# Slot placement and turn-based semaphore counts for the per-head normalisation groups in the attention phase

A Trainium2 kernel in raw Bass, reviewed for correctness before it was run.

## The reference

~~~python
import numpy as np
import jax
import jax.numpy as jnp
def _softmax(x, axis=-1):
    return jax.nn.softmax(x, axis=axis)
def _gelu(x):
    return jax.nn.gelu(x, approximate=True)
def _silu(x):
    return jax.nn.silu(x)
def _sigmoid(x):
    return jax.nn.sigmoid(x)
def _layernorm(x, axis=-1, eps=1e-05):
    m = jnp.mean(x, axis=axis, keepdims=True)
    v = jnp.var(x, axis=axis, keepdims=True)
    return (x - m) / jnp.sqrt(v + eps)
def _scatter_add(tgt, idx, src, axis=0):
    return tgt.at[idx].add(src)
def _segment_sum(src, seg, n):
    return jax.ops.segment_sum(src, seg, n)
kernel_name = 'mk_vit_tower_cls_d1_tok_img1024_r4_d35e48'
def setup_inputs(seed: int=0):
    np.random.seed(seed)
    _w = jnp.asarray
    def _rec_inputs():
        import jax
        import jax.numpy as jnp
        _rk = jax.random.key(seed)
        x = -7.10856e-05 + 0.999911 * jax.random.normal(jax.random.fold_in(_rk, 1), (4, 512, 256, 4), jnp.float32)
        cls_tok = 0.02 * jax.random.normal(jax.random.fold_in(_rk, 5), (1, 1, 256), jnp.float32)
        return (x, cls_tok)
    x, cls_tok = _rec_inputs()
    def _L0_tok_setup():
        import jax, jax.numpy as jnp
        import numpy as np
        B, S, D, E = (8, 512, 256, 4)
        DE = 512
        key = jax.random.key(seed)
        k1, k2, k3, k4 = jax.random.split(key, 4)
        scale = 1.0 / np.sqrt(D)
        return {'expert_id': 0, 'freq_features': jax.random.normal(k1, (B, S, D, E), dtype=jnp.float32), 'W0': jax.random.normal(k2, (DE, D), dtype=jnp.float32) * scale, 'W1': jax.random.normal(k3, (DE, D), dtype=jnp.float32) * scale, 'Wo': jax.random.normal(k4, (D, DE), dtype=jnp.float32) * (1.0 / np.sqrt(DE))}
    _L0_tok_all = _L0_tok_setup()
    _L0_tok_in = {k: v for k, v in _L0_tok_all.items() if k in ('W0', 'W1', 'Wo')}
    del _L0_tok_all
    def _L0_attn_setup():
        import jax, jax.numpy as jnp
        import numpy as np
        import math
        N_EMBD = 256
        N_HEAD = 16
        HEAD_SIZE = N_EMBD // N_HEAD
        LAYER_IDX = 2
        LAMBDA_INIT = 0.8 - 0.6 * math.exp(-0.3 * (LAYER_IDX - 1))
        LN_EPS = 1e-05
        B, T = (4, 256)
        key = jax.random.key(seed)
        ks = jax.random.split(key, 11)
        s = 0.02
        return {'x': jax.random.normal(ks[0], (B, T, N_EMBD), dtype=jnp.float32), 'Wq1': jax.random.normal(ks[1], (N_EMBD, N_EMBD), dtype=jnp.float32) * s, 'Wq2': jax.random.normal(ks[2], (N_EMBD, N_EMBD), dtype=jnp.float32) * s, 'Wk1': jax.random.normal(ks[3], (N_EMBD, N_EMBD), dtype=jnp.float32) * s, 'Wk2': jax.random.normal(ks[4], (N_EMBD, N_EMBD), dtype=jnp.float32) * s, 'Wv': jax.random.normal(ks[5], (N_EMBD, 2 * N_EMBD), dtype=jnp.float32) * s, 'Wc': jax.random.normal(ks[6], (2 * N_EMBD, N_EMBD), dtype=jnp.float32) * s, 'lq1': jax.random.normal(ks[7], (N_HEAD, HEAD_SIZE), dtype=jnp.float32) * 0.1, 'lk1': jax.random.normal(ks[8], (N_HEAD, HEAD_SIZE), dtype=jnp.float32) * 0.1, 'lq2': jax.random.normal(ks[9], (N_HEAD, HEAD_SIZE), dtype=jnp.float32) * 0.1, 'lk2': jax.random.normal(ks[10], (N_HEAD, HEAD_SIZE), dtype=jnp.float32) * 0.1}
    _L0_attn_all = _L0_attn_setup()
    _L0_attn_in = {k: v for k, v in _L0_attn_all.items() if k in ('Wq1', 'Wq2', 'Wk1', 'Wk2', 'Wv', 'Wc', 'lq1', 'lk1', 'lq2', 'lk2')}
    del _L0_attn_all
    def _L0_ffn_setup():
        import jax, jax.numpy as jnp
        import numpy as np
        H = 256
        E = 64
        K = 8
        G = 8
        TOPK_GROUP = 4
        I_MOE = 128
        I_SHARED = 512
        SCALE = 2.5
        def relu2(x):
            return jnp.square(jax.nn.relu(x))
        def _route(xf, router_w, correction_bias):
            T = xf.shape[0]
            logits = xf @ router_w.T
            scores = jax.nn.sigmoid(logits)
            sfc = scores + correction_bias[None, :]
            grp = sfc.reshape(T, G, E // G)
            top2, _ = jax.lax.top_k(grp, 2)
            group_scores = top2.sum(-1)
            _, gidx = jax.lax.top_k(group_scores, TOPK_GROUP)
            gmask = jnp.zeros((T, G), sfc.dtype).at[jnp.arange(T)[:, None], gidx].set(1.0)
            emask = jnp.repeat(gmask, E // G, axis=1)
            masked = jnp.where(emask > 0, sfc, 0.0)
            _, tidx = jax.lax.top_k(masked, K)
            tw = jnp.take_along_axis(scores, tidx, axis=1)
            tw = tw / (tw.sum(-1, keepdims=True) + 1e-20)
            return (tidx, tw * SCALE)
        key = jax.random.key(seed)
        ks = jax.random.split(key, 7)
        x = jax.random.normal(ks[0], (2, 256, H), dtype=jnp.float32)
        router_w = jax.random.normal(ks[1], (E, H), dtype=jnp.float32) * 0.02
        correction_bias = jax.random.normal(ks[2], (E,), dtype=jnp.float32) * 0.01
        up_w = jax.random.normal(ks[3], (E, H, I_MOE), dtype=jnp.float32) * 0.02
        down_w = jax.random.normal(ks[4], (E, I_MOE, H), dtype=jnp.float32) * 0.02
        shared_up_w = jax.random.normal(ks[5], (H, I_SHARED), dtype=jnp.float32) * 0.02
        shared_down_w = jax.random.normal(ks[6], (I_SHARED, H), dtype=jnp.float32) * 0.02
        return {'x': x, 'router_w': router_w, 'correction_bias': correction_bias, 'up_w': up_w, 'down_w': down_w, 'shared_up_w': shared_up_w, 'shared_down_w': shared_down_w}
    _L0_ffn_all = _L0_ffn_setup()
    _L0_ffn_in = {k: v for k, v in _L0_ffn_all.items() if k in ('router_w', 'correction_bias', 'up_w', 'down_w', 'shared_up_w', 'shared_down_w')}
    del _L0_ffn_all
    return {'x': x, 'cls_tok': cls_tok, 'L0_tok_W0': _L0_tok_in['W0'], 'L0_tok_W1': _L0_tok_in['W1'], 'L0_tok_Wo': _L0_tok_in['Wo'], 'L0_attn_Wq1': _L0_attn_in['Wq1'], 'L0_attn_Wq2': _L0_attn_in['Wq2'], 'L0_attn_Wk1': _L0_attn_in['Wk1'], 'L0_attn_Wk2': _L0_attn_in['Wk2'], 'L0_attn_Wv': _L0_attn_in['Wv'], 'L0_attn_Wc': _L0_attn_in['Wc'], 'L0_attn_lq1': _L0_attn_in['lq1'], 'L0_attn_lk1': _L0_attn_in['lk1'], 'L0_attn_lq2': _L0_attn_in['lq2'], 'L0_attn_lk2': _L0_attn_in['lk2'], 'L0_ffn_router_w': _L0_ffn_in['router_w'], 'L0_ffn_correction_bias': _L0_ffn_in['correction_bias'], 'L0_ffn_up_w': _L0_ffn_in['up_w'], 'L0_ffn_down_w': _L0_ffn_in['down_w'], 'L0_ffn_shared_up_w': _L0_ffn_in['shared_up_w'], 'L0_ffn_shared_down_w': _L0_ffn_in['shared_down_w']}
def reference(x, cls_tok, L0_tok_W0, L0_tok_W1, L0_tok_Wo, L0_attn_Wq1, L0_attn_Wq2, L0_attn_Wk1, L0_attn_Wk2, L0_attn_Wv, L0_attn_Wc, L0_attn_lq1, L0_attn_lk1, L0_attn_lq2, L0_attn_lk2, L0_ffn_router_w, L0_ffn_correction_bias, L0_ffn_up_w, L0_ffn_down_w, L0_ffn_shared_up_w, L0_ffn_shared_down_w):
    import jax
    import jax.numpy as jnp
    def _L0_tok_ref(expert_id, freq_features, W0, W1, Wo):
        import jax, jax.numpy as jnp
        import numpy as np
        B, S, D, E = (8, 512, 256, 4)
        DE = 512
        x = freq_features[:, :, :, expert_id]
        gate = jax.nn.relu(jnp.einsum('bsd,ed->bse', x, W0))
        up = jnp.einsum('bsd,ed->bse', x, W1)
        hidden = gate * up
        out = jnp.einsum('bse,de->bsd', hidden, Wo)
        return out
    def _L0_attn_ref(x, Wq1, Wq2, Wk1, Wk2, Wv, Wc, lq1, lk1, lq2, lk2):
        import jax, jax.numpy as jnp
        import numpy as np
        import math
        N_EMBD = 256
        N_HEAD = 16
        HEAD_SIZE = N_EMBD // N_HEAD
        LAYER_IDX = 2
        LAMBDA_INIT = 0.8 - 0.6 * math.exp(-0.3 * (LAYER_IDX - 1))
        LN_EPS = 1e-05
        B, T = (4, 256)
        Bx, Tx, C = x.shape
        H, hs = (N_HEAD, HEAD_SIZE)
        scale = 1.0 / math.sqrt(hs)
        q1 = (x @ Wq1).reshape(Bx, Tx, H, hs)
        q2 = (x @ Wq2).reshape(Bx, Tx, H, hs)
        k1 = (x @ Wk1).reshape(Bx, Tx, H, hs)
        k2 = (x @ Wk2).reshape(Bx, Tx, H, hs)
        v = (x @ Wv).reshape(Bx, Tx, H, 2 * hs)
        att1 = jnp.einsum('bqhd,bkhd->bhqk', q1, k1) * scale
        att2 = jnp.einsum('bqhd,bkhd->bhqk', q2, k2) * scale
        causal = jnp.tril(jnp.ones((Tx, Tx), dtype=bool))
        neg_inf = jnp.float32(-jnp.inf)
        att1 = jnp.where(causal, att1, neg_inf)
        att2 = jnp.where(causal, att2, neg_inf)
        a1 = jax.nn.softmax(att1, axis=-1)
        a2 = jax.nn.softmax(att2, axis=-1)
        lam1 = jnp.exp(jnp.sum(lq1 * lk1, axis=-1))
        lam2 = jnp.exp(jnp.sum(lq2 * lk2, axis=-1))
        lam_full = lam1 - lam2 + LAMBDA_INIT
        att = a1 - lam_full[None, :, None, None] * a2
        y = jnp.einsum('bhqk,bkhd->bqhd', att, v)
        mu = jnp.mean(y, axis=-1, keepdims=True)
        var = jnp.mean(jnp.square(y - mu), axis=-1, keepdims=True)
        y = (y - mu) / jnp.sqrt(var + LN_EPS)
        y = y * (1.0 - LAMBDA_INIT)
        y = y.reshape(Bx, Tx, 2 * C)
        return y @ Wc
    def _L0_ffn_ref(x, router_w, correction_bias, up_w, down_w, shared_up_w, shared_down_w):
        import jax, jax.numpy as jnp
        import numpy as np
        H = 256
        E = 64
        K = 8
        G = 8
        TOPK_GROUP = 4
        I_MOE = 128
        I_SHARED = 512
        SCALE = 2.5
        def relu2(x):
            return jnp.square(jax.nn.relu(x))
        def _route(xf, router_w, correction_bias):
            T = xf.shape[0]
            logits = xf @ router_w.T
            scores = jax.nn.sigmoid(logits)
            sfc = scores + correction_bias[None, :]
            grp = sfc.reshape(T, G, E // G)
            top2, _ = jax.lax.top_k(grp, 2)
            group_scores = top2.sum(-1)
            _, gidx = jax.lax.top_k(group_scores, TOPK_GROUP)
            gmask = jnp.zeros((T, G), sfc.dtype).at[jnp.arange(T)[:, None], gidx].set(1.0)
            emask = jnp.repeat(gmask, E // G, axis=1)
            masked = jnp.where(emask > 0, sfc, 0.0)
            _, tidx = jax.lax.top_k(masked, K)
            tw = jnp.take_along_axis(scores, tidx, axis=1)
            tw = tw / (tw.sum(-1, keepdims=True) + 1e-20)
            return (tidx, tw * SCALE)
        B, S, Hd = x.shape
        xf = x.reshape(-1, Hd)
        T = xf.shape[0]
        tidx, tw = _route(xf.astype(jnp.float32), router_w, correction_bias)
        combine = jnp.zeros((T, E), xf.dtype).at[jnp.arange(T)[:, None], tidx].add(tw.astype(xf.dtype))
        def body(acc, ew):
            wu, wd, c = ew
            return (acc + c[:, None] * (relu2(xf @ wu) @ wd), None)
        routed, _ = jax.lax.scan(body, jnp.zeros_like(xf), (up_w, down_w, combine.T))
        shared = relu2(xf @ shared_up_w) @ shared_down_w
        return (routed + shared).reshape(B, S, Hd)
    h = _L0_tok_ref(0, x, L0_tok_W0, L0_tok_W1, L0_tok_Wo)
    h = jnp.concatenate([jnp.broadcast_to(cls_tok, (h.shape[0], 1, h.shape[2])), h], axis=1)
    h = h + _L0_attn_ref(_layernorm(h, axis=-1), L0_attn_Wq1, L0_attn_Wq2, L0_attn_Wk1, L0_attn_Wk2, L0_attn_Wv, L0_attn_Wc, L0_attn_lq1, L0_attn_lk1, L0_attn_lq2, L0_attn_lk2)
    h = h + _L0_ffn_ref(_layernorm(h, axis=-1), L0_ffn_router_w, L0_ffn_correction_bias, L0_ffn_up_w, L0_ffn_down_w, L0_ffn_shared_up_w, L0_ffn_shared_down_w)
    return h
_drawn_inputs = setup_inputs
def setup_inputs(seed=0):
    import zlib
    import numpy as np
    out = dict(_drawn_inputs(seed))
    spreads = {}
    factors = {'L0_attn_lq1': 7.348,
     'L0_attn_lk1': 6.875,
     'L0_attn_lq2': 7.63,
     'L0_attn_lk2': 7.619,
     'L0_ffn_correction_bias': 4.652}
    for name, (base, spread) in spreads.items():
        noise = np.random.default_rng([zlib.crc32(name.encode()), seed]).standard_normal(out[name].shape)
        drawn = base * np.exp(spread * noise) if base else spread * noise
        out[name] = jnp.asarray(drawn.astype(out[name].dtype))
    for name, factor in factors.items():
        out[name] = (out[name] * factor).astype(out[name].dtype)
    return out
~~~

## The kernel before

This version failed with a data race:

~~~text
RaceCondition: Single-core race (core 0)
WRITE(yrs) without proper synchronization with prior op WRITE(yrs) which is DVE instruction #218, but this WRITE is only synchronized with DVE instructions through #215.
Prior Instruction I-2515 : DVE TensorScalarPtr wait:S[yrs_sb]>=1 out=[dt.float32@yrs_set:[[16, 1], [1, 16]]] in=[dt.float32@yrs_set:[[16, 1], [1, 16]], 0.6444909324090307] op0=AluOpType.mult reverse0=False op1=AluOpType.bypass reverse1=False apply_transpose=False is_tensor_scalar_addr=False is_scalar_tensor_tensor=False is_tensor_tensor_scan=False negate_second_output=False  update:S[yrs_scaled]++1
Current Instruction I-198 :  PL TensorTensor wait:S[yvar_sb]>=2 out=[dt.float32@yrs_set:[[16, 128], [1, 16]]] in=[dt.float32@ysum_set+16:[[32, 128], [1, 16]], dt.float32@neg_half_set:[[16, 128], [1, 16]]] op=AluOpType.pow  update:S[yrs_sb]++1
~~~

Parts that the change does not touch are left out, as marked.

~~~python
from contextlib import ExitStack
import math
import concourse.bass as bass
from concourse import mybir
ALU = mybir.AluOpType
ACT = mybir.ActivationFunctionType
F32 = mybir.dt.float32
BF16 = mybir.dt.bfloat16
F32R = mybir.dt.float32r
AX_X = mybir.AxisListType.X
LN_EPS = 1e-05
LAMBDA_INIT = 0.8 - 0.6 * math.exp(-0.3 * (2 - 1))
ROUTE_SCALE = 2.5
MASKED = -1.0e30
def wait(eng, sem, value):
    if not (isinstance(value, int) and value <= 0):
        eng.wait_ge(sem, value)
def vit_layer(nc, x, cls_tok, W0, W1, Wo, Wq1, Wq2, Wk1, Wk2, Wv, Wc, lq1, lk1, lq2, lk2,
              router_w, correction_bias, up_w, down_w, shared_up_w, shared_down_w, out):
    B, S, D, E = x.shape
    P = 128
    T = S + 1
    DC = D // P
    DE = W0.shape[0]
    EC = DE // P
    H = lq1.shape[0]
    HS = lq1.shape[1]
    VD = 2 * HS
    HG = P // (2 * HS)
    NG = H // HG
    XT = S // P
    NQ = S // P
    NR = NQ + 1
    rn = [P] * NQ + [T - S]
    N = B * T
    NT = -(-N // P)
    tn = [min(P, N - P * t) for t in range(NT)]
    NX = up_w.shape[0]
    I = up_w.shape[2]
    NS = shared_up_w.shape[1] // I
    NE = NX + NS
    G = 8
    GE = NX // G
    TOPG = 4
    NU = 5
    u0 = [2 * (N * u // (2 * NU)) for u in range(NU + 1)]
    NP = -(-NT // 2)
    upto = [min(u for u in range(NU) if u0[u + 1] >= min(P * (t + 1), N)) for t in range(NT)]
    h_dram = nc.dram_tensor("h_scratch", [N, D], F32, kind="Internal").ap()
    o_dram = nc.dram_tensor("o_scratch", [N, D], F32, kind="Internal").ap()
    out_rows = out.rearrange("b t d -> (b t) d")
    with ExitStack() as ctx:
        def sb(name, shape, dt=F32):
            return ctx.enter_context(nc.sbuf_tensor(name, shape, dt))
        def sem(name):
            return ctx.enter_context(nc.semaphore(name))
        ps = ctx.enter_context(nc.psum_tensor("ps", [P, 8, 512], F32))
        TC = 3 * HS
        ident = sb("ident", [P, P])
        identb = sb("identb", [P, P], BF16)
        causal = sb("causal", [P, P], BF16)
        sel = sb("sel", [P, 2, 2, HG, P], F32R)
        which = sb("which", [P, HG, 2])
        blk = sb("blk", [P, NG, TC])
        qblk = sb("qblk", [P, 2, NG * TC + P - TC], F32R)
# ... lines 66 to 68 left out
        cls_row = sb("cls_row", [1, D])
        neg_half = sb("neg_half", [P, HG * NQ])
        eps = sb("eps", [P, NR])
        unused = sb("unused", [P, 1])
# ... lines 73 to 105 left out
        att_t = sb("att_t", [P, po[NQ]])
        yraw = sb("yraw", [P, HG * NQ, VD])
        ytail = sb("ytail", [1, H, VD])
        y = sb("y", [P, HG * NQ, VD])
        ysum = sb("ysum", [P, 2, HG * NQ])
        ysq = sb("ysq", [P, HG * NQ, VD])
        yrs = sb("yrs", [P, HG * NQ])
        yn = sb("yn", [P, NR, H * VD])
        yt = sb("yt", [P, 2, H * VD // P, P])
# ... lines 115 to 124 left out
        names = """consts_in wtok_in wattn_in x_in pool_const dve_const setup lam_exp wt_ps wt_even wt_odd
# ... lines 126 to 128 left out
            s_ps max_sb exp_sb coef_sb att_sb att_ps attt_even attt_odd pv_ps y_sb
            nstep yc_sb ysq_sb yvar_sb yrs_sb yrs_scaled yn_sb yt_ps yt_sb pc_ps pc_sb h_out o_out""".split()
        sems = {n: sem(n) for n in names}
        (consts_in, wtok_in, wattn_in, x_in, pool_const, dve_const, setup, lam_exp, wt_ps, wt_even, wt_odd,
# ... lines 133 to 135 left out
         s_ps, max_sb, exp_sb, coef_sb, att_sb, att_ps, attt_even, attt_odd, pv_ps, y_sb,
         nstep, yc_sb, ysq_sb, yvar_sb, yrs_sb, yrs_scaled, yn_sb, yt_ps, yt_sb, pc_ps, pc_sb, h_out, o_out
         ) = (sems[n] for n in names)
        TP = 4
        YB = 6
        BG = 7
        SLOTS = H * NQ
        GU = 2 * EC
        NN = NG + 1
        L_ATT, L_TURN, L_PV = NQ, NQ + 1, NQ + 3
        last_slot = SLOTS - 1 + L_PV
        TAIL_SLOT = SLOTS + NQ - 1
        PACE = 0.9
        NORM_Y = 3
# ... lines 150 to 167 left out
        def schedule(first, last):
            at = [[] for _ in range(2 * (last_slot + 1))]
            for n in range(1, H):
                at[2 * (NQ * n - 3) + 1].append(("rp", 2 * n, 0))
                at[2 * (NQ * n - 2)].append(("rp", 2 * n + 1, 0))
            free = [2 * sl + half for sl in range(TAIL_SLOT) for half in range(2)
                    if (sl % NQ, half) in ((0, 0), (0, 1), (1, 0), (2, 1), (3, 0)) and (sl < SLOTS or half == 1)]
            todo = [("v", i, 0, 4, 0) for i in range(NQ)]
            todo += [(kind, i, -1, {"yt": 1, "pc": 4}[kind], 2 * NORM_Y) for kind, i in projection_pieces]
            todo += [("v", NQ, 0, 4, 0), ("tt", 0, 0, 2, 0), ("tv", 0, 0, 10, 0), ("ty", 0, 0, 2, 0)]
            todo += [(kind, i, 1, {"x": 1, "gu": 4, "to": 4, "xh": 1, "qkt": 15}[kind], 0)
                     for kind, i in token_pieces()]
            todo += [("qk", j, 1, 4, 2 * (NQ * (HG * (j // 2 + 1) - 1) - 1)) for j in range(2 * NG)]
            total = sum(job[3] for job in todo)
            done = 0
            stats_from = 0
            for kind, i, t, share, first_half in todo:
                if kind == "xh":
                    first_half = stats_from + 2 * NQ
                pace = PACE * 2 * TAIL_SLOT * done / total
                k = min(f for f in free if f >= max(first_half, pace))
                free = [f for f in free if f > k]
                done += share
                if kind == "to":
                    stats_from = k
                if not (first and t < 0) and not (last and t > 0):
                    at[k].append((kind, i, t))
            if not last:
                at[2 * SLOTS].append(("rp", 0, 1))
                at[2 * SLOTS + 2].append(("rp", 1, 1))
            return at
        prologue = ([(k, i, 0) for k, i in token_pieces()] + [("qk", j, 0) for j in range(2 * NG)]
                    + [("rp", 0, 0), ("rp", 1, 0)])
        plan = schedule(False, False)
        slot_of = {piece: k // 2 for k, at_k in enumerate(plan) for piece in at_k}
        last_piece = [piece for at_k in plan for piece in at_k][-1]
        centre_slot = [slot_of[("ty", 0, 0)] + 1] + [NQ * HG * k + L_PV for k in range(1, NG)]
        norm_rows = [slot_of[("xh", i, 1)] - 1 for i in range(NR)]
        def bank_of(k):
            return {(0, 1): 1, (1, 1): 3}.get((k // 2 % NQ, k % 2), BG) if k < 2 * SLOTS else BG
        def score_view(i):
            nk, k = P * (i + 1), 2 * (i % 2)
            if 2 * nk <= 512:
                return ps[:, k, :].rearrange("p (m n) -> p m n", m=2)[:, :, 0:nk]
            return ps[:, k:k + 2, 0:nk]
        def left(kind, i, t):
            return {"x": (x_sb, t * DC + (i + 1)), "gu": (hid_sb, t * GU + (i + 1)), "to": (h_sb, t * NR + (i + 1)),
                    "xh": (xht_sb, t * NR + (i + 1)), "qk": (lo_sb, t * (2 * NG) + (i + 1)), "qkt": (qkt_lo, t + 1),
                    "v": (v_sb, t * NR + (i + 1)), "tt": (tt_sb, t + 1), "tv": (tm_sb, t + 1), "ty": (ty_sb, t + 1),
                    "rp": ((rpq_sb, rpk_sb)[i % 2], t * H + (i // 2 + 1)),
                    "yt": (yt_sb, t * NR + (i + 1)), "pc": (pc_sb, t * NR + (i + 1))}[kind]
        block = ctx.enter_context(nc.Block())
        def load_x(sp, b):
            sp.dma_start(xraw[:, :, :], x[b].rearrange("(t p) d e -> p t (d e)", p=P)).then_inc(x_in, 16)
        @block.sync
        def _(sp):
            sp.dma_start(w0_raw, W0.rearrange("(c p) d -> p c d", p=P)).then_inc(wtok_in, 16)
            sp.dma_start(w1_raw, W1.rearrange("(c p) d -> p c d", p=P)).then_inc(wtok_in, 16)
            sp.dma_start(wo_raw, Wo.rearrange("(c p) d -> p c d", p=P)).then_inc(wtok_in, 16)
            load_x(sp, 0)
            for k, w in enumerate((lq1, lk1, lq2, lk2)):
                sp.dma_start(lam_in[:, k, :, :], w.partition_broadcast(P)).then_inc(consts_in, 16)
            sp.dma_start(cls_row[0:1, :], cls_tok.rearrange("a b d -> (a b) d")).then_inc(consts_in, 16)
            for w, dst in (((Wq1, Wq2), wq), ((Wk1, Wk2), wk)):
                for m in range(2):
                    for c in range(DC):
                        sp.dma_start(dst[:, c, :].rearrange("p (j m k) -> p j m k", m=2, k=HS)[:, :, m, :],
                                     w[m][c * P:(c + 1) * P, :].rearrange("p (j k) -> p j k", k=HS)
                                     ).then_inc(wattn_in, 16)
            sp.dma_start(wv[:, :, :], Wv.rearrange("(c p) d -> p c d", p=P)).then_inc(wattn_in, 16)
# ... lines 238 to 255 left out
            store(B - 2, pc_sb, o, o_dram, o_out)
            store(B - 1, pc_sb, o, o_dram, o_out)
            sp.wait_ge(h_out, 16 * NR * B)
            sp.wait_ge(o_out, 16 * NR * B)
        @block.gpsimd
        def _(pool):
            nc.gpsimd.memset(ident[:, :], 0.0).then_inc(pool_const, 1)
            nc.gpsimd.memset(causal[:, :], 0.0).then_inc(pool_const, 1)
            nc.gpsimd.memset(first_row[:, :], 0.0).then_inc(pool_const, 1)
            nc.gpsimd.memset(own_head[:, :], 1.0).then_inc(pool_const, 1)
            nc.gpsimd.memset(neg_half[:, :], -0.5).then_inc(pool_const, 1)
            nc.gpsimd.memset(eps[:, :], LN_EPS).then_inc(pool_const, 1)
            nc.gpsimd.memset(ones[:, :], 1.0).then_inc(pool_const, 1)
            pool.wait_ge(pool_const, 7)
            nc.gpsimd.affine_select(out=ident[:, :], in_=ident[:, :], compare_op=ALU.not_equal, fill=1.0,
                                    base=0, pattern=[[-1, P]], channel_multiplier=1).then_inc(pool_const, 1)
            nc.gpsimd.affine_select(out=causal[:, :], in_=causal[:, :], compare_op=ALU.is_ge, fill=MASKED,
                                    base=0, pattern=[[-1, P]], channel_multiplier=1).then_inc(pool_const, 1)
            nc.gpsimd.affine_select(out=own_head[:, :], in_=own_head[:, :], compare_op=ALU.is_ge, fill=0.0,
                                    base=0, pattern=[[1, H * VD]], channel_multiplier=-VD).then_inc(pool_const, 1)
            pool.wait_ge(pool_const, 10)
            nc.gpsimd.affine_select(out=own_head[:, :], in_=own_head[:, :], compare_op=ALU.is_ge, fill=0.0,
                                    base=VD - 1, pattern=[[-1, H * VD]], channel_multiplier=VD
                                    ).then_inc(pool_const, 1)
            nc.gpsimd.tensor_copy(identb[:, :], ident[:, :]).then_inc(pool_const, 1)
            nc.gpsimd.memset(first_row[0:1, 0:1], 1.0).then_inc(pool_const, 1)
            def norm_scale(t):
                wait(pool, mv_sb, t * NR + NR)
                nc.gpsimd.tensor_tensor(rs[:, :], mv[:, :, 1], eps[:, :], ALU.add).then_inc(veps_sb, 1)
                pool.wait_ge(veps_sb, t + 1)
                nc.gpsimd.tensor_tensor(rs[:, :], rs[:, :], neg_half[:, 0:NR], ALU.pow).then_inc(rs_sb, 1)
            def head_scale(b, k):
                m = 1 if k == 0 else P
                pool.wait_ge(yc_sb, b * NN + (k + 1))
                nc.gpsimd.tensor_tensor(ysq[0:m, :, :], y[0:m, :, :], y[0:m, :, :], ALU.mult).then_inc(ysq_sb, 1)
                pool.wait_ge(yvar_sb, b * NN + (k + 1))
                nc.gpsimd.tensor_tensor(yrs[0:m, :], ysum[0:m, 1, :], neg_half[0:m, :], ALU.pow).then_inc(yrs_sb, 1)
            def batch(b, first, last):
                if not first:
                    head_scale(b - 1, NG)
                todo = [(centre_slot[k], k) for k in range(NG)]
                if not last:
                    todo.append((slot_of[("to", NR - 1, 1)], None))
                for _, k in sorted(todo, key=lambda e: e[0]):
                    if k is None:
                        norm_scale(b + 1)
                    else:
                        head_scale(b, k)
            norm_scale(0)
            batch(0, True, False)
            with pool.Fori(1, B - 1) as b:
                batch(b, False, False)
            batch(B - 1, False, True)
            head_scale(B - 1, NG)
        @block.scalar
        def _(act):
            act.wait_ge(dve_const, 6)
            nc.scalar.activation(lam_s[:, :, :], lam_s[:, :, :], ACT.Exp).then_inc(lam_exp, 1)
            for n, (_, dst) in enumerate(wt_jobs):
                if n % 2 == 0:
                    act.wait_ge(wt_ps, n + 1)
                    nc.scalar.copy(dst, ps[:, n % 8, 0:P]).then_inc(wt_even, 1)
            def piece(kind, i, t, bank):
                src = ps[:, bank, :]
                if kind == "x":
                    act.wait_ge(x_ps, t * DC + (i + 1))
                    wait(act, gu_ps, t * GU)
                    nc.scalar.copy(xt_tok[:, i, :], src).then_inc(x_sb, 1)
                elif kind == "gu":
                    act.wait_ge(gu_ps, t * GU + (i + 1))
                    wait(act, hid_sb, t * GU + max(i - 1, 0))
                    nc.scalar.activation(gate[:, i % 2, :], src[:, 0:S // 2], ACT.Relu).then_inc(gate_sb, 1)
                elif kind == "xh":
                    act.wait_ge(xht_ps, t * NR + (i + 1))
                    wait(act, v_ps, t * NR)
                    nc.scalar.copy(xt[:, :, P * i:P * i + rn[i]],
                                   src[:, 0:DC * rn[i]].rearrange("p (c n) -> p c n", c=DC)).then_inc(xht_sb, 1)
                elif kind == "qk":
                    g = i // 2
                    act.wait_ge(qk_ps, t * (2 * NG) + (i + 1))
                    wait(act, rp_ps, t * (2 * H) - 2 * H + 2 * HG * (g + 1))
                    dst = (qs, ks)[i % 2]
                    nc.scalar.activation(dst[:, 0, g, 0:S], src, ACT.Copy, scale=(HS ** -0.5, 1.0)[i % 2]
                                         ).then_inc(hi_sb, 1)
                elif kind == "qkt":
                    act.wait_ge(qkt_ps, t + 1)
                    wait(act, ts_ps, t)
                    nc.scalar.activation(qs[:, 0, :, S:T].rearrange("p g n -> p (g n)"), src[:, 0:NG], ACT.Copy,
                                         scale=HS ** -0.5)
                    nc.scalar.activation(ks[:, 0, :, S:T].rearrange("p g n -> p (g n)"), src[:, NG:2 * NG], ACT.Copy
                                         ).then_inc(qkt_hi, 1)
                elif kind == "v":
                    m = rn[i]
                    act.wait_ge(v_ps, t * NR + (i + 1))
                    wait(act, pv_ps, t * SLOTS)
                    wait(act, tv_ps, t)
                    nc.scalar.copy(v[0:m, i, :], src[0:m, :]).then_inc(v_sb, 1)
                elif kind == "rp" and i % 2 == 0:
                    n = i // 2
                    act.wait_ge(rp_ps, t * (2 * H) + (i + 1))
                    wait(act, s_ps, t * SLOTS + NQ * (n - 1))
                    for m in range(2):
                        rows = slice(4 * HS * m, 4 * HS * (m + 1))
                        q = nc.scalar.copy(q4[rows, n % 2, m, :], src[rows, :])
                    q.then_inc(rpq_sb, 1)
                elif kind == "yt":
                    act.wait_ge(yt_ps, t * NR + (i + 1))
                    nc.scalar.copy(yt[:, i % 2, :, 0:rn[i]],
                                   src[:, 0:H * VD // P * rn[i]].rearrange("p (c n) -> p c n", n=rn[i])
# ... lines 365 to 368 left out
            def tail_exp(b):
                act.wait_ge(tmax_sb, b + 1)
                wait(act, tatt_sb, b)
                nc.scalar.activation(pt[:, :], ps[0:TC, 0:2, :].rearrange("p k n -> p (k n)")[:, 0:T], ACT.Exp,
                                     bias=negt[:, 0:1], accum_out=lt[:, 0:1]).then_inc(texp_sb, 1)
                act.wait_ge(texp_sb, b + 1)
                wait(act, tt_ps, b)
                nc.scalar.copy(pt2[:, :], pt[2 * HS:3 * HS, :])
                nc.scalar.copy(lt2[:, :], lt[2 * HS:3 * HS, :]).then_inc(tcopy_sb, 1)
            def batch(b, first, last):
                at = schedule(first, last)
                for s in range(last_slot + 1):
                    c = s - L_TURN - 1
                    if c >= 0 and c < SLOTS and c % 2 == 1:
                        i = c % NQ
                        act.wait_ge(att_ps, b * SLOTS + (c + 1))
                        wait(act, pv_ps, b * SLOTS + max(c - NQ + 1, 0))
                        nc.scalar.copy(att_t[:, po[i]:po[i + 1]], ps[:, TP + 1, 0:P * (i + 1)]).then_inc(attt_odd, 1)
                    for kind, i, dt in at[2 * s]:
# ... lines 388 to 390 left out
                    if s < SLOTS:
                        n, i = divmod(s, NQ)
                        nk = P * (i + 1)
                        act.wait_ge(max_sb, b * SLOTS + (s + 1))
                        wait(act, att_ps, b * SLOTS + (s - 2 * NQ + 1 if n >= 2 else 0))
                        for m in range(2):
                            e = nc.scalar.activation(pr[:, n % 2, m, po[i]:po[i] + nk], score_view(i)[:, m, :],
# ... lines 398 to 414 left out
        def _(dve):
# ... lines 416 to 431 left out
            for qk, places in enumerate((((0, 1), (2, 3)), ((0, 2), (1, 3)))):
                for part in range(2):
                    for j in range(HG):
                        for c in places[part]:
                            cp = nc.vector.tensor_copy(
# ... lines 437 to 440 left out
            for g in range(NG):
                for m in range(2):
                    cp = nc.vector.tensor_copy(blk[:, g, 2 * HS * m + HG * g:2 * HS * m + HG * (g + 1)],
                                               which[:, :, m])
            cp.then_inc(setup, 1)
# ... lines 446 to 458 left out
            def piece(kind, i, t, bank):
                src = ps[:, bank, :]
                if kind == "gu":
                    c, half = divmod(i, 2)
                    dve.wait_ge(gate_sb, t * GU + (i + 1))
                    wait(dve, to_ps, t * NR)
                    nc.vector.tensor_tensor(hid_tok[:, c, 1 + S // 2 * half:1 + S // 2 * (half + 1)], gate[:, i % 2, :],
                                            src[:, S // 2:S], ALU.mult).then_inc(hid_sb, 1)
                elif kind == "to":
                    m = rn[i]
                    dve.wait_ge(to_ps, t * NR + (i + 1))
                    wait(dve, h_out, t * (NR * 16))
                    nc.vector.tensor_copy(h[0:m, i, :], src[0:m, 0:D]).then_inc(h_sb, 1)
                    dve.wait_ge(h_sb, t * NR + (i + 1))
# ... lines 473 to 499 left out
                elif kind == "rp" and i % 2 == 1:
                    n = i // 2
                    dve.wait_ge(rp_ps, t * (2 * H) + (i + 1))
                    wait(dve, s_ps, t * SLOTS + NQ * (n - 1))
                    nc.vector.tensor_copy(k4[:, n % 2, :], src).then_inc(rpk_sb, 1)
                elif kind == "tt":
# ... lines 506 to 508 left out
                elif kind == "tv":
                    dve.wait_ge(tv_ps, t + 1)
                    nc.vector.tensor_tensor(tm[:, :], own_head[:, :], src[0:H, :], ALU.mult).then_inc(tm_sb, 1)
                elif kind == "ty":
                    dve.wait_ge(ty_ps, t + 1)
                    nc.vector.tensor_copy(ytail[:, :, :].rearrange("p h d -> p (h d)"), src[0:1, :]
                                          ).then_inc(ty_sb, 1)
            def normalise(t, i):
                m = rn[i]
                dve.wait_ge(rs_sb, t + 1)
                wait(dve, xht_ps, t * NR + max(i - 1, 0))
                nc.vector.tensor_scalar(xh[0:m, i % 2, :], h[0:m, i, :], mv[0:m, i, 0:1], rs[0:m, i:i + 1],
                                        ALU.subtract, ALU.mult).then_inc(xh_sb, 1)
            def tail_max(b):
                dve.wait_ge(ts_ps, b + 1)
                nc.vector.tensor_reduce(negt[:, :], ps[0:TC, 0:2, :].rearrange("p k n -> p (k n)")[:, 0:T], AX_X,
                                        ALU.max, negate=True).then_inc(tmax_sb, 1)
            def tail_combine(b):
                dve.wait_ge(tcopy_sb, b + 1)
                nc.vector.reciprocal(rt[:, 0:1], lt[0:H, :]).then_inc(tstep, 1)
                nc.vector.reciprocal(rt[:, 1:2], lt2[:, :]).then_inc(tstep, 1)
                dve.wait_ge(tstep, b * 4 + 2)
                nc.vector.tensor_tensor(ct[:, :], rt[:, 1:2], neg_lam_col[:, :], ALU.mult).then_inc(tstep, 1)
                dve.wait_ge(tstep, b * 4 + 3)
                nc.vector.tensor_scalar(pt2[:, :], pt2[:, :], ct[:, 0:1], None, ALU.mult).then_inc(tstep, 1)
                dve.wait_ge(tstep, b * 4 + 4)
                nc.vector.scalar_tensor_tensor(out=pt2[:, :], in0=pt[0:H, :], scalar=rt[:, 0:1], in1=pt2[:, :],
                                               op0=ALU.mult, op1=ALU.add).then_inc(tatt_sb, 1)
            def coefs(b, n):
                dve.wait_ge(exp_sb, b * SLOTS + NQ * (n + 1))
                nc.vector.reciprocal(rc[:, n % 2, :, :], lsum[:, n % 2, :, :]).then_inc(coef_sb, 1)
                dve.wait_ge(coef_sb, b * (2 * H) + (2 * n + 1))
                nc.vector.scalar_tensor_tensor(out=coef[:, n % 2, :], in0=lsum[:, n % 2, 0, :],
                                               scalar=neg_lam[:, n:n + 1], in1=rc[:, n % 2, 1, :], op0=ALU.mult,
                                               op1=ALU.mult).then_inc(coef_sb, 1)
                dve.wait_ge(coef_sb, b * (2 * H) + (2 * n + 2))
            def take_y(b, n):
                dve.wait_ge(pv_ps, b * SLOTS + NQ * (n + 1))
                nc.vector.tensor_tensor(yraw[:, NQ * (n % HG):NQ * (n % HG + 1), :],
                                        ps[:, YB, 0:NQ * VD].rearrange("p (i d) -> p i d", d=VD),
                                        rc[:, n % 2, 0, :].unsqueeze(2).to_broadcast([P, NQ, VD]), ALU.mult
                                        ).then_inc(y_sb, 1)
            def centre(b, k):
                m = 1 if k == 0 else P
                c = b * (3 * NN) + 3 * k
                if k:
                    dve.wait_ge(y_sb, b * H + HG * k)
                else:
                    dve.wait_ge(ty_sb, b + 1)
                src = yraw if k else ytail
                nc.vector.tensor_reduce(ysum[0:m, 0, :], src[0:m, :, :], AX_X, ALU.add).then_inc(nstep, 1)
                dve.wait_ge(nstep, c + 1)
                nc.vector.tensor_scalar(ysum[0:m, 0, :], ysum[0:m, 0, :], 1.0 / VD, None, ALU.mult).then_inc(nstep, 1)
                dve.wait_ge(nstep, c + 2)
                nc.vector.tensor_tensor(y[0:m, :, :], src[0:m, :, :],
                                        ysum[0:m, 0, :].unsqueeze(2).to_broadcast([m, HG * NQ, VD]), ALU.subtract
                                        ).then_inc(yc_sb, 1)
            def spread(b, k):
                m = 1 if k == 0 else P
                c = b * (3 * NN) + 3 * k
                dve.wait_ge(ysq_sb, b * NN + (k + 1))
                nc.vector.tensor_reduce(ysum[0:m, 1, :], ysq[0:m, :, :], AX_X, ALU.add).then_inc(nstep, 1)
                dve.wait_ge(nstep, c + 3)
                nc.vector.tensor_scalar(ysum[0:m, 1, :], ysum[0:m, 1, :], 1.0 / VD, LN_EPS, ALU.mult, ALU.add
                                        ).then_inc(yvar_sb, 1)
            def scale_y(b, k):
                m = 1 if k == 0 else P
                dve.wait_ge(yrs_sb, b * NN + (k + 1))
                nc.vector.tensor_scalar(yrs[0:m, :], yrs[0:m, :], 1.0 - LAMBDA_INIT, None, ALU.mult
                                        ).then_inc(yrs_scaled, 1)
                dve.wait_ge(yrs_scaled, b * NN + (k + 1))
                if k == 0:
                    wait(dve, yt_ps, b * NR)
                    nc.vector.tensor_tensor(yn[0:1, NQ, :].rearrange("p (h d) -> p h d", d=VD), y[0:1, :, :],
                                            yrs[0:1, :].unsqueeze(2).to_broadcast([1, HG * NQ, VD]), ALU.mult
                                            ).then_inc(yn_sb, 1)
                    return
                for j in range(HG):
                    hd = HG * (k - 1) + j
                    last = nc.vector.tensor_tensor(
                        yn[:, 0:NQ, VD * hd:VD * (hd + 1)], y[:, NQ * j:NQ * (j + 1), :],
                        yrs[:, NQ * j:NQ * (j + 1)].unsqueeze(2).to_broadcast([P, NQ, VD]), ALU.mult)
                last.then_inc(yn_sb, 1)
            def batch(b, first, last):
                at = schedule(first, last)
                for s in range(last_slot + 1):
                    c = s - L_TURN - 1
                    if c >= 0 and c < SLOTS and c % 2 == 0:
                        i = c % NQ
                        dve.wait_ge(att_ps, b * SLOTS + (c + 1))
                        wait(dve, pv_ps, b * SLOTS + max(c - NQ + 1, 0))
                        nc.vector.tensor_copy(att_t[:, po[i]:po[i + 1]], ps[:, TP, 0:P * (i + 1)]
                                              ).then_inc(attt_even, 1)
                    if s < SLOTS:
                        n, i = divmod(s, NQ)
                        dve.wait_ge(s_ps, b * SLOTS + (s + 1))
                        nc.vector.tensor_reduce(negm[:, n % 2, i, :], score_view(i), AX_X, ALU.max, negate=True
                                                ).then_inc(max_sb, 1)
                    for kind, i, dt in at[2 * s]:
                        piece(kind, i, b + dt, bank_of(2 * s))
                    c = s - L_ATT
                    if c >= 0 and c < SLOTS:
                        n, i = divmod(c, NQ)
                        if i == 0:
                            coefs(b, n)
                        cut = slice(po[i], po[i + 1])
# ... lines 615 to 622 left out
                    for kind, i, dt in at[2 * s + 1]:
                        piece(kind, i, b + dt, bank_of(2 * s + 1))
                    if s >= L_PV + NQ - 1 and (s - L_PV) % NQ == NQ - 1:
                        take_y(b, (s - L_PV) // NQ)
                    if not last:
                        for i in range(NR):
# ... lines 629 to 637 left out
                    for k in range(NG):
                        if s == centre_slot[k]:
                            centre(b, k)
                        if s == centre_slot[k] + 1:
                            spread(b, k)
                        if s == centre_slot[k] + 3:
                            scale_y(b, k)
            for k, (kind, i, t) in enumerate(prologue):
# ... lines 646 to 658 left out
        def _(pe):
# ... lines 660 to 672 left out
            def piece(kind, i, t, bank):
# ... lines 674 to 730 left out
                elif kind == "rp":
                    n, qk = divmod(i, 2)
                    g, j = divmod(n, HG)
                    src = (qs, ks)[qk]
                    pe.wait_ge(lo_sb, t * (2 * NG) + (2 * g + qk + 1))
# ... lines 736 to 757 left out
                elif kind == "yt":
                    m = rn[i]
                    pe.wait_ge(yn_sb, t * NN + NN)
                    if m < P:
                        take_waits(dst)
                    for c in range(H * VD // P):
                        last = nc.tensor.transpose(dst[:, c * m:(c + 1) * m], yn[0:m, i, c * P:(c + 1) * P],
                                                   ident[0:m, 0:m])
                    last.then_inc(yt_ps, 1)
                elif kind == "pc":
                    m = rn[i]
# ... lines 769 to 773 left out
            def tail_scores(b):
                wait(pe, exp_sb, b * SLOTS)
                pe.wait_ge(qblk_sb, b + 1)
                pe.wait_ge(lo_sb, b * (2 * NG) + 2 * NG)
# ... lines 778 to 808 left out
            def turn(b, c):
                n, i = divmod(c, NQ)
                pe.wait_ge(att_sb, b * SLOTS + (c + 1))
                wait(pe, attt_even if c % 2 == 0 else attt_odd, b * (SLOTS // 2) + c // 2)
                for j in range(i + 1):
                    last = nc.tensor.transpose(ps[:, TP + c % 2, P * j:P * (j + 1)],
                                               pr[:, n % 2, 0, po[i] + P * j:po[i] + P * (j + 1)], ident[:, :])
                last.then_inc(att_ps, 1)
            def values(b, c):
# ... lines 818 to 821 left out
                if i == 0:
                    wait(pe, y_sb, b * H + n)
                for j in range(i + 1):
                    last = nc.tensor.matmul(ps[:, YB, VD * i:VD * (i + 1)], att_t[:, po[i] + P * j:po[i] + P * (j + 1)],
# ... lines 826 to 867 left out
    with ExitStack() as ctx:
        def sb(name, shape, dt=F32):
            return ctx.enter_context(nc.sbuf_tensor(name, shape, dt))
        def sem(name):
            return ctx.enter_context(nc.semaphore(name))
        ps = ctx.enter_context(nc.psum_tensor("ps2", [P, 8, 512], F32))
# ... lines 874 to 898 left out
        WC = DC * I + D
        UPW = slice(0, DC * I)
        DNW = slice(DC * I, WC)
# ... lines 902 to 945 left out
        UP = 0
        DN = 5
        LG = 5
# ... lines 949 to 994 left out
        @block.gpsimd
        def _(pool):
            nc.gpsimd.memset(ident[:, :], 0.0).then_inc(pool_c2, 1)
            nc.gpsimd.memset(half[:, :], -0.5).then_inc(pool_c2, 1)
            nc.gpsimd.memset(lower[:, :, :], 0.0).then_inc(pool_c2, 1)
            nc.gpsimd.memset(zeros[:, :], 0.0).then_inc(pool_c2, 1)
            pool.wait_ge(pool_c2, 4)
            nc.gpsimd.affine_select(out=ident[:, :], in_=ident[:, :], compare_op=ALU.not_equal, fill=1.0,
                                    base=0, pattern=[[-1, P]], channel_multiplier=1).then_inc(pool_c2, 1)
            nc.gpsimd.affine_select(out=lower[:, :, :], in_=lower[:, :, :], compare_op=ALU.is_ge, fill=1.0,
                                    base=0, pattern=[[-1, G], [1, G]], channel_multiplier=0).then_inc(pool_c2, 1)
            for k in range(5):
# ... lines 1007 to 1009 left out
                a, z = ts[0], ts[-1] + 1
                pool.wait_ge(mv_sb, z)
                nc.gpsimd.tensor_scalar(rs[:, a:z], mv[:, a:z, 1], LN_EPS, None, ALU.add).then_inc(veps_sb, 1)
                pool.wait_ge(veps_sb, k + 1)
                nc.gpsimd.tensor_tensor(rs[:, a:z], rs[:, a:z], half[:, a:z], ALU.pow).then_inc(rs_sb, 1)
            def split_up(n, slot):
                nc.gpsimd.tensor_tensor(wh[:, slot, UPW], wr[:, slot, UPW], zeros[:, UPW], ALU.add
                                        ).then_inc(uph_sb, 1)
                pool.wait_ge(uph_sb, n + 1)
                nc.gpsimd.tensor_tensor(wl[:, slot, UPW], wr[:, slot, UPW], wh[:, slot, UPW].bitcast(F32),
                                        ALU.subtract).then_inc(upl_sb, 1)
            def split_down(n, slot):
                nc.gpsimd.tensor_tensor(wh[:, slot, DNW], wr[:, slot, DNW], zeros[:, 0:D], ALU.add
                                        ).then_inc(downh_sb, 1)
                pool.wait_ge(downh_sb, n + 1)
                nc.gpsimd.tensor_tensor(wl[:, slot, DNW], wr[:, slot, DNW], wh[:, slot, DNW].bitcast(F32),
                                        ALU.subtract).then_inc(downl_sb, 1)
            pool.wait_ge(shared_in, (DC + 1) * 16)
            split_up(0, 0)
            for t in range(NT):
                cols = slice(P * t, P * t + tn[t])
                pool.wait_ge(x2h_sb, t + 1)
                nc.gpsimd.tensor_tensor(x2l[:, :, cols], x2t[:, :, cols], x2h[:, :, cols].bitcast(F32), ALU.subtract
                                        ).then_inc(x2l_sb, 1)
# ... lines 1034 to 1037 left out
            for k in range(2):
                pool.wait_ge(up_in[k], 16)
                split_up(NS + k, NS + k)
                pool.wait_ge(down_in[k], 16)
                split_down(NS + k, NS + k)
            with pool.Fori(0, NX // 2 - 1) as j:
                e = j * 2 + 2
                for k in range(2):
                    pool.wait_ge(up_in[k], e * 8 + 16)
                    pool.wait_ge(up_ps, (e + (NS - 1 + k)) * NU)
                    split_up(e + (NS + k), NS + k)
                    pool.wait_ge(down_in[k], e * 8 + 16)
                    pool.wait_ge(down_ps, (e + (NS - 1 + k)) * NP)
                    split_down(e + (NS + k), NS + k)
        @block.scalar
        def _(act):
# ... lines 1054 to 1067 left out
            def expert(n, k):
# ... lines 1069 to 1075 left out
                for u in range(NU):
                    act.wait_ge(up_ps, n * NU + (u + 1))
                    wait(act, sq_sb, n * NU + max(u - 1, 0))
                    nc.scalar.activation(r[:, u % 2, 0:u0[u + 1] - u0[u]], ps[:, UP + u, 0:u0[u + 1] - u0[u]], ACT.Relu
                                         ).then_inc(relu_sb, 1)
# ... lines 1081 to 1309 left out
_INS = ['x', 'cls_tok', 'L0_tok_W0', 'L0_tok_W1', 'L0_tok_Wo', 'L0_attn_Wq1', 'L0_attn_Wq2', 'L0_attn_Wk1',
# ... lines 1311 to 1313 left out
_OUTS = [((4, 513, 256), 'float32')]
def kernel(**inputs):
# ... lines 1316 to 1321 left out
    for name in _INS:
        a = _np.ascontiguousarray(inputs[name])
        arrays[f"in_{name}_dram"] = a
        args.append(nc.dram_tensor(f"in_{name}_dram", a.shape, _mybir.dt.from_np(a.dtype), kind="ExternalInput").ap())
    for i, (shape, dtype) in enumerate(_OUTS):
        dt = _mybir.dt.from_np(_np.dtype(dtype))
        args.append(nc.dram_tensor(f"out_{i}_dram", shape, dt, kind="ExternalOutput").ap())
# ... lines 1329 to 1333 left out
~~~

## The change

The per-head normalisation runs five groups per batch through one shared set of buffers: the single tail row (group 0) and four groups of four heads. The change picks a slot for the tail row that is at least `NQ` slots from every other group of the batch, so that each group finishes before the next one starts. Because the tail row may no longer come first, a `turn_of` table gives each group its place in the real order. The chain's waits on `nstep`, `yc_sb`, `ysq_sb`, `yvar_sb`, `yrs_sb` and `yrs_scaled` now count by that place instead of by the group's index, and the wait that guards `yn` against the previous batch's transposes is now issued by the group whose place is first.

~~~diff
--- before.py
+++ after.py
@@ -200,9 +200,12 @@
                     + [("rp", 0, 0), ("rp", 1, 0)])
         plan = schedule(False, False)
         slot_of = {piece: k // 2 for k, at_k in enumerate(plan) for piece in at_k}
         last_piece = [piece for at_k in plan for piece in at_k][-1]
-        centre_slot = [slot_of[("ty", 0, 0)] + 1] + [NQ * HG * k + L_PV for k in range(1, NG)]
+        centre_slot = [0] + [NQ * HG * k + L_PV for k in range(1, NG)]
+        centre_slot[0] = min(c for c in range(slot_of[("ty", 0, 0)] + 1, SLOTS)
+                             if all(abs(c - other) >= NQ for other in centre_slot[1:]))
+        turn_of = [sum(c < centre_slot[k] for c in centre_slot) for k in range(NG)] + [NG]
         norm_rows = [slot_of[("xh", i, 1)] - 1 for i in range(NR)]
         def bank_of(k):
             return {(0, 1): 1, (1, 1): 3}.get((k // 2 % NQ, k % 2), BG) if k < 2 * SLOTS else BG
         def score_view(i):
@@ -285,11 +288,11 @@
                 pool.wait_ge(veps_sb, t + 1)
                 nc.gpsimd.tensor_tensor(rs[:, :], rs[:, :], neg_half[:, 0:NR], ALU.pow).then_inc(rs_sb, 1)
             def head_scale(b, k):
                 m = 1 if k == 0 else P
-                pool.wait_ge(yc_sb, b * NN + (k + 1))
+                pool.wait_ge(yc_sb, b * NN + (turn_of[k] + 1))
                 nc.gpsimd.tensor_tensor(ysq[0:m, :, :], y[0:m, :, :], y[0:m, :, :], ALU.mult).then_inc(ysq_sb, 1)
-                pool.wait_ge(yvar_sb, b * NN + (k + 1))
+                pool.wait_ge(yvar_sb, b * NN + (turn_of[k] + 1))
                 nc.gpsimd.tensor_tensor(yrs[0:m, :], ysum[0:m, 1, :], neg_half[0:m, :], ALU.pow).then_inc(yrs_sb, 1)
             def batch(b, first, last):
                 if not first:
                     head_scale(b - 1, NG)
@@ -549,9 +552,9 @@
                                         rc[:, n % 2, 0, :].unsqueeze(2).to_broadcast([P, NQ, VD]), ALU.mult
                                         ).then_inc(y_sb, 1)
             def centre(b, k):
                 m = 1 if k == 0 else P
-                c = b * (3 * NN) + 3 * k
+                c = b * (3 * NN) + 3 * turn_of[k]
                 if k:
                     dve.wait_ge(y_sb, b * H + HG * k)
                 else:
                     dve.wait_ge(ty_sb, b + 1)
@@ -564,22 +567,23 @@
                                         ysum[0:m, 0, :].unsqueeze(2).to_broadcast([m, HG * NQ, VD]), ALU.subtract
                                         ).then_inc(yc_sb, 1)
             def spread(b, k):
                 m = 1 if k == 0 else P
-                c = b * (3 * NN) + 3 * k
-                dve.wait_ge(ysq_sb, b * NN + (k + 1))
+                c = b * (3 * NN) + 3 * turn_of[k]
+                dve.wait_ge(ysq_sb, b * NN + (turn_of[k] + 1))
                 nc.vector.tensor_reduce(ysum[0:m, 1, :], ysq[0:m, :, :], AX_X, ALU.add).then_inc(nstep, 1)
                 dve.wait_ge(nstep, c + 3)
                 nc.vector.tensor_scalar(ysum[0:m, 1, :], ysum[0:m, 1, :], 1.0 / VD, LN_EPS, ALU.mult, ALU.add
                                         ).then_inc(yvar_sb, 1)
             def scale_y(b, k):
                 m = 1 if k == 0 else P
-                dve.wait_ge(yrs_sb, b * NN + (k + 1))
+                dve.wait_ge(yrs_sb, b * NN + (turn_of[k] + 1))
                 nc.vector.tensor_scalar(yrs[0:m, :], yrs[0:m, :], 1.0 - LAMBDA_INIT, None, ALU.mult
                                         ).then_inc(yrs_scaled, 1)
-                dve.wait_ge(yrs_scaled, b * NN + (k + 1))
+                dve.wait_ge(yrs_scaled, b * NN + (turn_of[k] + 1))
+                if turn_of[k] == 0:
+                    wait(dve, yt_ps, b * NR)
                 if k == 0:
-                    wait(dve, yt_ps, b * NR)
                     nc.vector.tensor_tensor(yn[0:1, NQ, :].rearrange("p (h d) -> p h d", d=VD), y[0:1, :, :],
                                             yrs[0:1, :].unsqueeze(2).to_broadcast([1, HG * NQ, VD]), ALU.mult
                                             ).then_inc(yn_sb, 1)
                     return
~~~

## The check

The check is the build for the chip, then a run in the instruction-level simulator with its race detector on. The run must end, and the outputs must be finite and agree with the reference within bounds. The ways it can end:

A. it passes
B. a data race: two accesses to the same memory (SBUF, PSUM or DRAM) that nothing orders, a PSUM bank conflict among them
C. a semaphore race: a wait that different increments can meet, or an increment or clear that is not ordered with a wait and can change what the wait sees
D. deadlock or hang: instructions wait on each other for ever, whether the build finds the cycle, the simulator stops, or the run times out
E. NaN or inf turns up in an output or on the way
F. wrong values: finite, but they differ from the reference by more than the check allows
G. a read of memory that was never written or still holds another tile's data, or an access out of bounds
H. the build refuses the kernel: no space, an operand or instruction that the hardware rules do not allow, or a check of the builder such as low-precision accumulation
I. the chip stops the program with an error

## The review, before the run

**Numbers.** `NQ`=4, `HG`=4, `NG`=4, `H`=16, `SLOTS`=64, `NN`=5, `L_PV`=7, so the head groups centre at slots 23, 39 and 55. In `schedule`, the shares total 165 (taking two `x`, eight `gu`, five `to`, five `xh` and one `qkt`). With 57 shares done before `ty`, its pace is about 41.7, so it lands in half 42, slot 21. The old tail slot was therefore 22, which matches the reported race: `scale_y(0)` at slot 25 followed `spread(1)` at slot 24.

The new rule rejects 22 to 26 and takes 27, since |27−23| = 4. Then `turn_of` = [1, 0, 2, 3, 4].

**DVE order in one batch.** centre(1) is at 23, spread(1) at 24 and scale_y(1) at 26. centre(0) is at 27, spread(0) at 28 and scale_y(0) at 30. Group 2 starts at 39. No two chains overlap. Pool sorts by `centre_slot`, so its order is 1, 0, 2, 3 and agrees with `turn_of`.

**`yrs`.** Pool's pow for group 0 waits `yvar_sb >= 5b+2`. That increment comes from spread(0) at slot 28, after both the scaling of `yrs` and the `yn` products of group 1 at slot 26. The reported pair is ordered. Groups 2 and 3 have wider gaps.

**`ysum`.** spread(0) rewrites row 1 on partition 0. Pool's earlier read of that row is closed by `dve.wait_ge(yrs_sb, b * NN + (turn_of[k] + 1))` in scale_y(1).

**`y` and `ysq`.** centre(0) overwrites `y[0:1]` at slot 27. Pool's read of `y` for group 1 was closed by the `ysq_sb` wait in spread(1), and DVE's own read was at slot 26. DVE waits on `nstep` before the new write, which orders the same-engine hazard. Pool rewrites `ysq[0:1]` only after `yc_sb >= 5b+2`, which follows DVE's read in spread(1).

**`nstep`.** There are three increments per group and 15 per batch. Group 1 uses base 15b+0 and group 0 uses 15b+3. Groups 2 and 3 use 15b+6 and 15b+9, and group `NG` uses 15b+12. The last group runs early in the next batch and ends at 15(b+1), where the next turn 0 starts. All increments are in DVE order.

**`yc_sb`, `ysq_sb`, `yvar_sb`, `yrs_sb`, `yrs_scaled`.** Each gets one increment per group, five per batch, and waits at 5b+turn+1. This holds for the first batch, the `Fori(1, B - 1)` trips and the last batch. Pool's `head_scale(b - 1, NG)` uses turn 4, giving 5b.

**`yn`.** The first writer is now group 1. The moved `wait(dve, yt_ps, b * NR)` sits under `turn_of[k] == 0`, before either product. Group 0 writes row `NQ` later on the same engine. The `yt` pieces end by about slot 15 and the wait is at slot 26, so there is no cycle with PE. PE still waits for all five increments with `t * NN + NN`, so order inside the batch does not matter there.

**`ytail`, `yraw`.** `ty` fills `ytail` at slot 21 and centre(0) reads it at 27. The next fill is a batch later. take_y(3) is at 22, centre(1) at 23 and take_y(4) at 26, all unchanged.

**Pool progress.** `to` 4 lands near slot 40, so `norm_scale` follows head_scale(2), whose last need is spread(2) at slot 40. DVE first needs `rs` near slot 43. No cycle appears.

**Build, shapes, numerics.** The candidate set for `min` is not empty. All turn indices are Python integers, and no shape, dtype or allocation changes. The values are unchanged.

**Least trust.** The omitted DVE code that runs centre, spread and scale_y for `(b - 1, NG)` at the start of a batch deserves the least trust, together with everything after batch 0's slot 25. The previous run stopped there, so any older fault beyond it is untested in this schedule. The visible helpers are consistent if those calls finish before slot 23; `NORM_Y = 3` suggests they do.

Chances: A 79%, B 8%, C 2%, D 4%, E 1%, F 4%, G 1%, H 0.5%, I 0.5%.

Forecast: A

## The result

The version passed the check.

## Why

The earlier run decides what had to be cured. Pool's 128-partition pow into `yrs`, waiting `yvar_sb>=2`, was ordered with DVE only through #215. The one-partition scaling of `yrs`, #218, came later. The tail row and the first head group were therefore overlapping in one set of buffers.

By the review's count, the `ty` piece lands in slot 21, so the old tail chain ran at slots 22, 23 and 25. Group 1 ran at 23, 24 and 26, so `spread` of group 1 raised `yvar_sb` before `scale_y` of group 0. The new condition `abs(c - other) >= NQ` moves the tail row to 27, with `turn_of` = [1, 0, 2, 3, 4]. This count rests partly on `token_pieces` and `projection_pieces`, whose lines are left out. The chain's last step is at offset 3, so a gap of 4 puts one chain wholly before the next on DVE.

**`yrs`.** Pool's pow for group 0 waits `yvar_sb, b * NN + (turn_of[k] + 1)`, which is 5b+2. DVE gives that increment at slot 28, after the scaling and the products of group 1 at slot 26. Had Pool no other wait on a later DVE instruction, a wait that came from a DVE instruction before that scaling would bring the reported race back, and one from between the scaling and the products would leave the products' reads of `yrs` unordered.

**`y`, `ysq` and `ysum`.**
- The group 0 subtraction rewrites `y[0:1]` at slot 27, after the last read at slot 26.
- Pool's read of `y` for group 1 is closed by the `ysq_sb` wait in `spread`.
- `ysum` row 1 is closed by the `yrs_sb` wait in `scale_y`.
- Row 0 of `ysum` is read by group 1's subtraction. That read is closed through `yc_sb`, Pool's multiply and `ysq_sb` before slot 27.

A gap of 3 would have chosen slot 26. There the loop over `k` takes `centre(b, 0)` before `scale_y(b, 1)`, so group 1 would scale a `y` whose first partition already held the tail row. This is not run.

**Counts.** Each chain semaphore gets one increment per group, five a batch, and `nstep` gets three per group. DVE's slot order, Pool's `sorted(todo, ...)` and `turn_of` agree. Group `NG` has turn 4 and runs last, so each batch ends on a multiple of `NN`. Had Pool kept `k + 1` on `yc_sb`, group 1, which Pool takes first, would wait for 5b+2. DVE gives that only in `centre` of group 0 at slot 27, but it would already stand at slot 24 on the `ysq_sb` that Pool has yet to raise, a deadlock. This is not run.

**`yn`.** Its first writer is now group 1, and `if turn_of[k] == 0:` moves the `yt_ps` wait in front of it. Left under `k == 0`, the wait would come only at slot 30, after group 1's write. Whether another wait on PE, such as the `ty_ps` wait in slot 21 or one in the lines left out, would still cover that write is not settled.

The pass shows that the run ended, that no race was reported and that the values agree. It does not show that 4 is the smallest safe gap, nor that the rule suits other shapes. The condition compares only slots inside one batch. It does not test the distance to the previous batch's `NG` chain, which runs at the start of the batch in lines left out; if that chain ends near slot 3, as `NORM_Y` suggests, slot 27 leaves ample room.

## On a chip

The pass does not show run time or the accuracy of Pool's `pow` on a chip; nothing shown measures either here. By the Trainium skill's SBUF page, a VectorE instruction with two SBUF inputs contends with a GpSimd instruction that reads SBUF, so the two halves of this chain and their neighbours may block one another, which costs time rather than correctness.

## The review in hindsight

The forecast was right. The deciding step was to place the groups in slots (23, 24, 26 against 27, 28, 30) and then to take the reported pair again: the `yvar_sb >= 5b+2` increment now follows group 1's last use of `yrs`. The old slot of 22 was derived from the schedule and checked against the earlier report, which gave the new slot some support.

The second useful step was to compare three orders: the DVE slots, Pool's sort and `turn_of`. A renumbering can fail where one engine keeps the old order. The moved `yt_ps` wait was also recognised as belonging to the first writer of `yn`.

There is one small gap. The review discussed row 1 of `ysum` and passed over row 0, which group 0's reduction overwrites after group 1's subtraction reads it. The `yc_sb` and `ysq_sb` handshake closes it, so the verdict is unaffected. The caution about the lines left out was fair, and the pass answers it for these inputs.

## What to carry to other kernels

When several work items take turns in one buffer set, compare the gap between their start slots with the offset of the chain's last step; a consumer's wait on an early step of one item does not cover a later step of the previous item that is issued after it. When a schedule change reorders the items, recompute every semaphore threshold that counts the items from the item's place in the real order, and check that each engine issues in that same order. A guard for reuse across batches belongs to whichever item now writes first.
